# A change to a kernel

A Trainium2 kernel in raw Bass. Each change is traced through the code before it is run; then its result is given, and at the end why.

## The inputs

The reference program's inputs, by name, type and shape:

~~~text
x: float32 [4096, 256]
adj: bool [4096, 4096]
L0_gnn_masked_x: float32 [4096, 256]
L0_gnn_Wlq: float32 [256, 256]
L0_gnn_Wlk: float32 [256, 256]
L0_gnn_Wlv: float32 [256, 256]
L0_gnn_blv: float32 [256]
L0_gnn_Wgq: float32 [256, 256]
L0_gnn_Wgk: float32 [256, 256]
L0_gnn_Wgv: float32 [256, 256]
L0_gnn_bgv: float32 [256]
L0_gnn_Wes: float32 [256, 1]
L0_gnn_Wev: float32 [256, 256]
L0_gnn_bev: float32 [256]
L0_ffn_ln_g: float32 [256]
L0_ffn_ln_b: float32 [256]
L0_ffn_attn_w: float32 [256, 256]
L0_ffn_attn_b: float32 [256]
L0_ffn_gate_w: float32 [8, 256]
L0_ffn_fc1_w: float32 [8, 1024, 256]
L0_ffn_fc1_b: float32 [8, 1024]
L0_ffn_fc2_w: float32 [8, 256, 1024]
L0_ffn_fc2_b: float32 [8, 256]
L0_ffn_next_w: float32 [256, 256]
L0_ffn_next_b: float32 [256]
~~~

## The kernel

This version passes the check below. Parts that the changes do not touch are left out, as marked.

~~~python
import concourse.bass as bass
from concourse import mybir
from contextlib import ExitStack
fp32 = mybir.dt.float32
fp32r = mybir.dt.float32r
uint8 = mybir.dt.uint8
ALU = mybir.AluOpType
ACT = mybir.ActivationFunctionType
AX = mybir.AxisListType
N, D, E, HID = 4096, 256, 8, 1024
P = 128
KD = D // P
# ... lines 13 to 21 left out
WLV, WEV, WATT, WNEXT = range(4)
BLOCKS = E
KT = NT
TILES = BLOCKS * KT
LEAD = 5
LAG = KT + LEAD
# ... lines 28 to 30 left out
VRING = 3
def wait(engine, semaphore, value):
    if isinstance(value, int) and value <= 0:
        return
    engine.wait_ge(semaphore, value)
# ... lines 36 to 42 left out
def gnn_moe_kernel(nc, x, mx, mxT, adj, wlqT, wlkT, wgkT, wgqT, wgv, bgv, wes, wlv, blv, wev, bev,
# ... lines 44 to 51 left out
    whi_dram = scratch("whi_scratch", (P, 4, KD, D))
    wlo_dram = scratch("wlo_scratch", (P, 4, KD, D))
    kt_dram = scratch("kt_scratch", (BLOCKS, P, TG, D))
    ctx = ExitStack()
    with ctx:
# ... lines 57 to 74 left out
        def sem(name):
            return ctx.enter_context(nc.semaphore(name))
        settled = {}
        def settle(engine):
            if engine.engine not in settled:
                settled[engine.engine] = sem(f"settled_{len(settled)}")
            engine.sem_inc(settled[engine.engine], 1)
# ... lines 82 to 111 left out
        v_in = rings("v_in", [P, VRING, 2, 2 * D], fp32r)
# ... lines 113 to 134 left out
        table_in = rings("table_in", [P, 1])
        st6 = rings("st6", [P, TG, 6])
        mv = rings("mv", [P, 2, TG, 2])
        veps = rings("veps", [P, TG])
        mhalf = rings("mhalf", [P, TG])
        rstd = rings("rstd", [P, 2, TG])
        nmr = rings("nmr", [P, 2, TG])
        lng = rings("lng", [P, KD])
        lnb = rings("lnb", [P, KD])
        xsum = rings("xsum", [P, KD, NG])
        xtotal = rings("xtotal", [P, KD])
        def under_slot(first, last):
            return region(slots_at + first * SLOT, slots_at + (last + 1) * SLOT)
        qw = under_slot(15, 15)("qw", [P, KD, D])
        w_all = under_slot(16, 19)("w_all", [P, 4, KD, D])
        w_low = under_slot(20, 23)("w_low", [P, 4, KD, D], fp32r)
        w_high = under_slot(24, 27)("w_high", [P, 4, KD, D], fp32r)
        xg = under_slot(28, 31)("xg", [P, 2, TG, D])
        lnf = under_slot(32, 33)("lnf", [P, TG, D])
        wgv_in = under_slot(34, 34)("wgv_in", [P, KD, D])
        wq_in = under_slot(35, 36)("wq_in", [P, 2, KD, D])
        second = region(q_at + 6 * SLOT, q_at + 8 * SLOT)
        qw_hi = second("qw_hi", [P, KD, D], fp32r)
        qw_lo = second("qw_lo", [P, KD, D], fp32r)
        tops = region(rings_at, q_at)
        wlv0_b = tops("wlv0_b", [P, D])
        blv_row = tops("blv_row", [1, D])
        xbar_c = tops("xbar_c", [P, KD, P])
        ones = tops("ones", [P, P])
        share = tops("share", [P, P])
        before = region(flow_at, uT_at + 4 * SLOT)
        mg_lo = before("mg_lo", [P, 2, KD, CH], fp32r)
        mg_raw = nc.alloc_sbuf_tensor_at("mg_raw", [P, 2, KD, CH], fp32, offset=flow_at)
        mg_hi = before("mg_hi", [P, 2, KD, CH], fp32r)
        vst = before("vst", [P, TG, 2 * D], fp32r)
        before("unused", [P, CH])
        q_out = before("q_out", [P, KD, CH])
        mx0 = before("mx0", [P, TG, D])
        x_in = [sem(f"x_in{i}") for i in range(2)]
        mg_in = [sem(f"mg_in{i}") for i in range(2)]
        wq_loaded, wg_loaded, w_loaded, rows_loaded, wlv_loaded = (
            sem(n) for n in ("wq_loaded", "wg_loaded", "w_loaded", "rows_loaded", "wlv_loaded"))
        ident_ready, consts_ready, ones_ready = sem("ident_ready"), sem("consts_ready"), sem("ones_ready")
        stats_done, mv_ready, veps_ready, rstd_ready, ln_ready = (
            sem(n) for n in ("stats_done", "mv_ready", "veps_ready", "rstd_ready", "ln_ready"))
        nmr_ready, vhi_ready, vlo_ready, v_stored, tr_done, thi_ready, tlo_ready = (
            sem(n) for n in ("nmr_ready", "vhi_ready", "vlo_ready", "v_stored", "tr_done", "thi_ready", "tlo_ready"))
        mhi_ready, mlo_ready, mlo_0_ready, q_done, q_copied, q_stored = (
            sem(n) for n in ("mhi_ready", "mlo_ready", "mlo_0_ready", "q_done", "q_copied", "q_stored"))
        qw_done, qw_ready, qwhi_ready, qwlo_ready, gw_done, gw_ready = (
            sem(n) for n in ("qw_done", "qw_ready", "qwhi_ready", "qwlo_ready", "gw_done", "gw_ready"))
        xtotal_ready, xbar_ready, xbar_added, xbar_fixed, rows_done, attc_done, attg_ready = (
            sem(n) for n in ("xtotal_ready", "xbar_ready", "xbar_added", "xbar_fixed", "rows_done",
                             "attc_done", "attg_ready"))
        wlv_ready, whi_ready, wlo_ready, w_stored, row_ready = (
            sem(n) for n in ("wlv_ready", "whi_ready", "wlo_ready", "w_stored", "row_ready"))
        q0hi_ready, attcol_ready, wes_loaded, mx0_loaded = (sem(n) for n in ("q0hi_ready", "attcol_ready", "wes_loaded", "mx0_loaded"))
        q_loaded = [sem(f"q_loaded{i}") for i in range(2)]
        adj_in = [sem(f"adj_in{i}") for i in range(2)]
        v_loaded = [sem(f"v_loaded{i}") for i in range(VRING)]
        mx_loaded, qhi_ready, qlo_ready = sem("mx_loaded"), sem("qhi_ready"), sem("qlo_ready")
        def load_queries(sp, n):
# ... lines 197 to 204 stand in the diff
            sp.dma_start(mxt[:, :], mx[row:row + P]).then_inc(mx_loaded, 16)
        s_ps = [ps(ctx, f"s_ps{i}") for i in range(3)]
        u_ps = [ps(ctx, f"u_ps{k}") for k in range(KD)]
        kept_ps = ps(ctx, "kept_ps")
        mb_ps = ps(ctx, "mb_ps")
        mt_ps = ps(ctx, "mt_ps")
        tr_ps, q_ps = u_ps, [mb_ps, mt_ps]
        qw_ps, gw_ps, attc_ps = s_ps
        score_done, bias_ready, masked, kept, centred = (
            sem(n) for n in ("score_done", "bias_ready", "masked", "kept", "centred"))
        phi_ready, pall_ready, plo_ready, pv_done = (sem(n) for n in ("phi_ready", "pall_ready", "plo_ready", "pv_done"))
        late_low_ready = sem("late_low_ready")
        turned, local_ready, top_ready, spread_ready, spread_done = (
            sem(n) for n in ("turned", "local_ready", "top_ready", "spread_ready", "spread_done"))
        extra_dotted, extra_topped, gap_ready, extra_exped = (
            sem(n) for n in ("extra_dotted", "extra_topped", "gap_ready", "extra_exped"))
        u0_copied, u1_copied, uhigh_ready, ulow_ready, u_stored = (
            sem(n) for n in ("u0_copied", "u1_copied", "uhigh_ready", "ulow_ready", "u_stored"))
        sum_done, gsum_ready, den_ready, rden_ready, coef_ready, coef_stored = (
            sem(n) for n in ("sum_done", "gsum_ready", "den_ready", "rden_ready", "coef_ready", "coef_stored"))
        STEPS = TILES + LAG
        def ends_block(t):
            x = t - LAG
            return x // KT - 1 if x >= KT and x % KT == 0 else None
        def sum_bank(n):
            return kept_ps if n == BLOCKS - 1 else mt_ps
        LAST = TILES - KT
        FREED = TILES - SLOTS + 3
        def is_late(y):
            return y >= LAST + 4 and y % 3 == 2
        def late_lows(y):
            return sum(is_late(i) for i in range(y))
        def freed(slot):
            return TILES - SLOTS + slot + 4
        def centred_in(t):
            y = t - LAG + AHEAD
            if y < LAST:
                return [y] if y >= 0 else []
            i = y - LAST
            return [z for z in range(LAST + 3 * i // 2, LAST + 3 * (i + 1) // 2) if z < TILES]
        HR = 4
        WLEFT = 3
        xt_ps, vp_ps, ap_ps = s_ps[2], s_ps[0], s_ps[1]
        h_ps, y_ps, zp_ps = [mb_ps, mt_ps], u_ps, kept_ps
        keys = region(lnT_at, slots_at)
        raw = keys("raw", [P, HB, 2 * D])
        e_hi = keys("e_hi", [P, HB, 2 * D], fp32r)
        e_lo = keys("e_lo", [P, HB, 2 * D], fp32r)
        w_hi = keys("w_hi", [P, 4, KD, D], fp32r)
        w_lo = keys("w_lo", [P, 4, KD, D], fp32r)
        early = region(rings_at, flow_at)
        x1_mid = early("x1_mid", [P, TG, D])
        uT_hi = early("uT_hi", [P, KD, CH], fp32r)
        uT_lo = early("uT_lo", [P, KD, CH], fp32r)
        mT = early("mT", [P, KD, CH])
        mT_hi = early("mT_hi", [P, KD, CH], fp32r)
        mx4 = early("mx4", [P, TG, D])
        x4 = early("x4", [P, TG, D])
        nextb_b = early("nextb_b", [P, D])
        oldest = region(slots_at + (SLOTS - 3) * SLOT, rings_at)
        comb = oldest("comb", [P, 2, D])
        res = oldest("res", [P, TG, D])
        spent = region(slots_at, slots_at + (SLOTS - 3) * SLOT)
        resm = spent("resm", [P, 2, D])
        x1_next = spent("x1_next", [P, TG, D])
        kt = spent("kt", [P, TG, D])
        mT_lo = spent("mT_lo", [P, KD, CH], fp32r)
        xf = spent("xf", [P, TG, D])
        xn = spent("xn", [P, TG, D])
        xa = spent("xa", [P, 2, CH])
        nT_hi = spent("nT_hi", [P, KD, RUN], fp32r)
        nT_lo = spent("nT_lo", [P, KD, RUN], fp32r)
        xT_hi = spent("xT_hi", [P, 2, KD, CH], fp32r)
        xT_lo = spent("xT_lo", [P, 2, KD, CH], fp32r)
        h_hi = spent("h_hi", [P, HR, CH], fp32r)
        h_lo = spent("h_lo", [P, HR, CH], fp32r)
        yf = spent("yf", [P, KD, CH])
        flow = region(flow_at, uT_at)
        hf = flow("hf", [P, HR, CH])
        y_hi = flow("y_hi", [P, KD, CH], fp32r)
        y_lo = flow("y_lo", [P, KD, CH], fp32r)
        zt = flow("zt", [P, 2, 2, D])
        zg = flow("zg", [P, 2, 2, D])
        results = region(uT_at, uT_at + 4 * SLOT)
        o4 = results("o4", [P, 2, 2, D])
        x1_here = results("x1_here", [P, TG, D])
# ... lines 291 to 296 stand in the diff
         proj_done, comb_ready, vp_taken, resm_ready, x1_ready) = (sem(n) for n in (
             "ehi_ready", "elo_ready", "mthi_ready", "mtlo_ready", "ktg_ready", "kt_ready", "kt_stored", "kt_loaded",
             "proj_done", "comb_ready", "vp_taken", "resm_ready", "x1_ready"))
        (half_ready, cst_done, cmv_ready, cve_ready, crstd_ready, xn_ready, xf_ready, nt_done, nthi_ready, ntlo_ready,
         att_done, xft_done, xaf_ready, xa_ready, xthi_ready, xtlo_ready) = (sem(n) for n in (
             "half_ready", "cst_done", "cmv_ready", "cve_ready", "crstd_ready", "xn_ready", "xf_ready", "nt_done",
             "nthi_ready", "ntlo_ready", "att_done", "xft_done", "xaf_ready", "xa_ready", "xthi_ready", "xtlo_ready"))
        (fc1_done, gelu_done, hhi_ready, hlo_ready, y_half_done, fc2_done, y_ready, yhi_ready, ylo_ready, z_done, zt_ready, zg_ready,
         o_ready, x1_saved, x1_moved) = (sem(n) for n in (
             "fc1_done", "gelu_done", "hhi_ready", "hlo_ready", "y_half_done", "fc2_done", "y_ready", "yhi_ready", "ylo_ready",
             "z_done", "zt_ready", "zg_ready", "o_ready", "x1_saved", "x1_moved"))
        def last_layer_bank(e, m):
            return h_ps[0] if e == E - 1 and m == 1 else zp_ps
        with nc.Block() as block:
            @block.sync
            def _(sp):
                def load_weights(e, i):
                    wait(sp, elo_ready, 8 * e - 6 + 2 * i)
                    sp.dma_start(raw[:, 2 * i:2 * i + 2], wffn[e, :, 2 * i:2 * i + 2]).then_inc(raw_in[i], 16)
                def load_results(n):
                    sp.dma_start(uT_hi[:, :, :].bitcast(fp32), uhi_dram[n]).then_inc(u_loaded, 16)
                    sp.dma_start(uT_lo[:, :, :].bitcast(fp32), ulo_dram[n]).then_inc(u_loaded, 16)
                    sp.dma_start(coef4[:, :, :], coef_dram[n]).then_inc(u_loaded, 16)
                    sp.dma_start(kt[:, :, :], kt_dram[n]).then_inc(kt_loaded, 16)
                def load_inputs(n):
                    load_turned(n)
                    load_rows(n)
                def load_turned(n):
                    for m in range(2):
                        row = m * (N // 2) + n * RUN
                        sp.dma_start(mT[:, :, m * RUN:(m + 1) * RUN], mxT[:, bass.ds(row, RUN)].rearrange("(k p) q -> p k q", p=P)).then_inc(mt_loaded, 16)
                def load_rows(n):
                    for m in range(2):
                        row = m * (N // 2) + n * RUN
                        tiles = slice(2 * m, 2 * m + 2)
                        sp.dma_start(mx4[:, tiles], mx[bass.ds(row, RUN)].rearrange("(t p) d -> p t d", p=P)).then_inc(x_loaded, 16)
                        sp.dma_start(x4[:, tiles], x[bass.ds(row, RUN)].rearrange("(t p) d -> p t d", p=P)).then_inc(x_loaded, 16)
                def load_tokens(n):
                    wait(sp, x1_ready, 2 * n)
                    load_results(n)
                    load_inputs(n)
                def store(e):
                    for m in range(2):
                        sp.wait_ge(o_ready, 2 * e + m + 1)
                        sp.dma_start(out[bass.ds(m * (N // 2) + e * RUN, RUN)].rearrange("(t p) d -> p t d", p=P),
                                     o4[:, m]).then_inc(out_stored[m], 16)
                def save(n):
                    sp.wait_ge(x1_ready, 2 * n + 2)
                    wait(sp, x1_moved, 16 * n)
                    sp.dma_start(x1_mid[:, :, :], x1_next[:, :, :]).then_inc(x1_saved, 16)
                def first_loads(t):
                    if t == TILES:
                        sp.wait_ge(score_done, TILES)
                        sp.wait_ge(masked, TILES)
                        sp.dma_start(uT_hi[:, :, :].bitcast(fp32), uhi_dram[0]).then_inc(u_loaded, 16)
                    if t == TILES + 1:
                        sp.dma_start(uT_lo[:, :, :].bitcast(fp32), ulo_dram[0]).then_inc(u_loaded, 16)
                        sp.dma_start(coef4[:, :, :], coef_dram[0]).then_inc(u_loaded, 16)
                    if t == TILES + 3:
                        load_turned(0)
                    if t == TILES + 6:
                        sp.wait_ge(pall_ready, freed(4))
                        sp.dma_start(kt[:, :, :], kt_dram[0]).then_inc(kt_loaded, 16)
                    if t == TILES + 5:
                        sp.dma_start(w_hi[:, WLV:WEV + 1].bitcast(fp32), whi_dram[:, WLV:WEV + 1]).then_inc(w_back, 16)
                    if t == TILES + 7:
                        sp.dma_start(w_lo[:, WLV:WEV + 1].bitcast(fp32), wlo_dram[:, WLV:WEV + 1]).then_inc(w_back, 16)
# ... lines 364 to 371 stand in the diff
                        sp.dma_start(w_hi[:, WNEXT].bitcast(fp32), whi_dram[:, WNEXT]).then_inc(w_late, 16)
                        sp.dma_start(w_lo[:, WNEXT].bitcast(fp32), wlo_dram[:, WNEXT]).then_inc(w_late, 16)
                        sp.dma_start(nextb_b[:, :], next_b.partition_broadcast(P)).then_inc(rows_back, 16)
                    if t == TILES + 25:
                        save(0)
                    if t == TILES + 27:
                        load_tokens(1)
                def load_x(g):
                    sp.dma_start(xg[:, g % 2], x[g * CH:(g + 1) * CH].rearrange("(t p) d -> p t d", p=P)).then_inc(x_in[g % 2], 16)
                def load_masked(g):
                    for m in range(2):
                        row = m * (N // 2) + g * RUN
                        sp.dma_start(mg_raw[:, g % 2, :, m * RUN:(m + 1) * RUN],
                                     mxT[:, row:row + RUN].rearrange("(k p) q -> p k q", p=P)).then_inc(mg_in[g % 2], 16)
                def group(g):
                    if g == 0:
                        sp.wait_ge(qw_done, 1)
                        for n, w in enumerate((wgkT, wgqT)):
                            sp.dma_start(wq_in[:, n], kblocks(w)).then_inc(wg_loaded, 16)
                        for n, w in enumerate((wlv, wev, attn_wT, next_wT)):
                            sp.dma_start(w_all[:, n], kblocks(w)).then_inc(w_loaded, 16)
                        sp.dma_start(wlv0_b[:, :], wlv[0].partition_broadcast(P)).then_inc(wlv_loaded, 16)
                        sp.dma_start(blv_row[:, :], blv[None, :]).then_inc(wlv_loaded, 16)
                    if g + 2 < NG:
                        sp.wait_ge(ln_ready, g + 1)
                        load_x(g + 2)
                    if g + 2 < NG:
                        sp.wait_ge(q_done, 2 * g + 2)
                        load_masked(g + 2)
                    if g == 3:
                        sp.wait_ge(wlo_ready, 4)
                        sp.dma_start(whi_dram, w_high[:, :, :, :].bitcast(fp32)).then_inc(w_stored, 16)
                        sp.dma_start(wlo_dram, w_low[:, :, :, :].bitcast(fp32)).then_inc(w_stored, 16)
                    if g == 4:
                        sp.dma_start(wes_b[:, :], wes.partition_broadcast(P)).then_inc(wes_loaded, 16)
                        for m in range(2):
                            sp.dma_start(mx0[:, 2 * m:2 * m + 2],
                                         mx[m * (N // 2):m * (N // 2) + RUN].rearrange("(t p) d -> p t d", p=P)).then_inc(mx0_loaded, 16)
                        sp.dma_start(wgv_in[:, :, :], kblocks(wgv)).then_inc(wg_loaded, 16)
                        for dst, row in ((gv_b, bgv), (bev_b, bev)):
                            sp.dma_start(dst[:, :], row.partition_broadcast(P)).then_inc(rows_loaded, 16)
                    sp.wait_ge(vlo_ready, g + 1)
                    sp.dma_start(v_dram[g * TG:(g + 1) * TG].rearrange("t p c -> p t c"), vst[:, :, :].bitcast(fp32)).then_inc(v_stored, 16)
                    if g > 0:
                        sp.wait_ge(q_copied, 2 * g)
                        sp.dma_start(q_dram[g], q_out[:, :, :]).then_inc(q_stored, 16)
                    if g + 1 > 1:
                        wait(sp, bias_ready, 4 * g)
                        load_adjacency(sp, g + 1)
                load_x(0)
                for n, w in enumerate((wlqT, wlkT)):
                    sp.dma_start(wq_in[:, n], kblocks(w)).then_inc(wq_loaded, 16)
                load_masked(0)
                load_x(1)
                load_masked(1)
                sp.dma_start(lng[:, :], ln_g).then_inc(rows_loaded, 16)
                sp.dma_start(lnb[:, :], ln_b).then_inc(rows_loaded, 16)
                sp.dma_start(attnb_c[:, :], attn_b).then_inc(rows_loaded, 16)
                load_adjacency(sp, 0)
                load_adjacency(sp, 1)
                for g in range(NG):
                    group(g)
                sp.wait_ge(q_stored, 16 * (NG - 1))
                load_queries(sp, 1)
                load_masked_rows(sp, 1, 0)
                sp.wait_ge(v_stored, 16 * NG)
                sp.wait_ge(q_done, 2 * NG)
                for i in range(VRING):
                    load_values(sp, i)
                sp.dma_start(b1_c[:, :], b1).then_inc(b_loaded, 16)
                sp.dma_start(b2_c[:, :], b2).then_inc(b_loaded, 16)
                for t in range(KT, STEPS + 8):
                    n, k = divmod(t, KT)
# ... lines 445 to 454 stand in the diff
                        load_queries(sp, n + 1)
                    if k in (7, 13, 19, 25) and n < BLOCKS:
                        m = 4 * n + (k - 7) // 6 + 1
                        if m < 4 * BLOCKS:
                            sp.wait_ge(extra_dotted, 2 * m)
                            load_masked_rows(sp, m // 4, m % 4)
                    ended = ends_block(t - 3)
                    if ended is not None:
                        sp.wait_ge(ulow_ready, 2 * ended + 2)
                        sp.dma_start(uhi_dram[ended], uT_high[:, :, :].bitcast(fp32)).then_inc(u_stored, 16)
                        sp.dma_start(ulo_dram[ended], uT_low[:, :, :].bitcast(fp32)).then_inc(u_stored, 16)
                    ended = ends_block(t - 6)
                    if ended is not None:
                        sp.wait_ge(coef_ready, 3 * ended + 3)
                        sp.dma_start(coef_dram[ended], coefs[:, 0:3]).then_inc(coef_stored, 16)
                    ended = ends_block(t - 20)
                    if ended is not None and ended < BLOCKS - 1:
                        sp.wait_ge(kt_ready, 4 * ended + 4)
                        sp.dma_start(kt_dram[ended], kt_out[:, :, :]).then_inc(kt_stored, 16)
                for i in range(4):
                    load_weights(1, i)
                for e in range(E + 1):
                    if e + 2 < E:
                        load_tokens(e + 2)
                    if e > 0:
                        store(e - 1)
                    if e < E:
                        sp.wait_ge(x1_saved, 16 * e + 16)
                        if e == 0:
                            sp.wait_ge(kt_ready, 4 * BLOCKS)
                            sp.dma_start(kt_dram[BLOCKS - 1], kt_out[:, :, :]).then_inc(kt_stored, 16)
                            sp.wait_ge(kt_stored, 16 * BLOCKS)
                            sp.wait_ge(u_stored, 32 * BLOCKS)
                        wait(sp, o_ready, 2 * e)
                        sp.dma_start(x1_here[:, :, :], x1_mid[:, :, :]).then_inc(x1_moved, 16)
                    if e + 1 < E:
                        save(e + 1)
                    if e + 2 < E:
                        for i in range(4):
                            load_weights(e + 2, i)
                sp.wait_ge(w_stored, 32)
                sp.wait_ge(u_stored, 32 * BLOCKS)
                sp.wait_ge(coef_stored, 16 * BLOCKS)
                for m in range(2):
                    sp.wait_ge(out_stored[m], 16 * E)
            @block.gpsimd
            def _(pool):
                def bias_of(t):
                    if t % 4 == 0:
                        g = t // 4
                        pool.wait_ge(adj_in[g % 2], 16 * (g // 2) + 16)
                    wait(pool, masked, t - 1)
                    nc.gpsimd.tensor_scalar(bias[:, t % 2], adj8[:, t // 4 % 2, t % 4 * CH:(t % 4 + 1) * CH], -MASKED, MASKED,
                                            ALU.mult, ALU.add).then_inc(bias_ready, 1)
                def low_weight(y):
                    pool.wait_ge(phi_ready, y + 1)
                    pool.wait_ge(pall_ready, y + 1)
                    wait(pool, pv_done, y - 1)
                    nc.gpsimd.tensor_tensor(out=p_lo[:, y % 2], in0=p_all[:, y % 2], in1=p_hi[:, y % 3].bitcast(fp32),
                                            op=ALU.subtract).then_inc(plo_ready, 1)
                def low_queries(n, k):
                    pool.wait_ge(qhi_ready, n)
# ... lines 517 to 563 left out
                def low_weight_matrix(n):
                    pool.wait_ge(whi_ready, n + 1)
                    w = (WEV, WNEXT, WLV, WATT)[n]
# ... lines 567 to 604 left out
                for t in range(KT, STEPS):
                    n, k = divmod(t, KT)
                    if t > 0 and t + 1 < TILES:
                        bias_of(t + 1)
                    y = t - LAG + AHEAD
                    if 0 <= y < TILES and not is_late(y):
# ... lines 611 to 617 left out
                    beside(t - LAG - LAST)
# ... lines 619 to 645 left out
            def _(dve):
# ... lines 647 to 702 left out
                def take_second(n):
                    dve.wait_ge(pv_done, KT * n + KT)
# ... lines 705 to 721 left out
                def late_low(y):
                    dve.wait_ge(phi_ready, y + 1)
                    dve.wait_ge(pall_ready, y + 1)
                    wait(dve, pv_done, y - 1)
# ... lines 726 to 937 left out
                for t in range(KT, STEPS):
# ... lines 939 to 942 left out
                    y = t - LAG + AHEAD - 1
                    if 0 <= y < TILES and is_late(y):
# ... lines 945 to 949 left out
                    if t < TILES:
# ... lines 951 to 964 left out
                    beside(t - LAG - LAST)
# ... lines 966 to 976 left out
            def _(act):
                def exponentials(y):
                    act.wait_ge(centred, y + 1)
                    wait(act, pv_done, y - 2)
# ... lines 981 to 990 left out
                def take_first(n):
                    act.wait_ge(pv_done, KT * n + KT)
# ... lines 993 to 1100 left out
                        high(y_hi[:, k], yf[:, k], yhi_ready)
                def normalise(g):
                    act.wait_ge(nmr_ready, g + 1)
                    act.wait_ge(ones_ready, 1)
                    wait(act, tr_done, 2 * g)
                    wait(act, vlo_ready, g)
                    for j in range(TG):
                        last = nc.scalar.activation(lnf[:, j, 1:D], xg[:, g % 2, j, 1:D], ACT.Identity, scale=rstd[:, g % 2, j:j + 1],
                                                    bias=nmr[:, g % 2, j:j + 1])
                    last.then_inc(ln_ready, 1)
                def high_masked_group(g):
                    act.wait_ge(mg_in[g % 2], 32 * (g // 2) + 32)
                    wait(act, q_done, 2 * g - 2)
                    nc.scalar.activation(mg_hi[:, g % 2], mg_raw[:, g % 2], ACT.Copy).then_inc(mhi_ready, 1)
                def high_weight_matrix(w):
                    nc.scalar.activation(w_high[:, w], w_all[:, w], ACT.Copy).then_inc(whi_ready, 1)
                normalise(0)
                high_masked_group(0)
                act.wait_ge(qw_ready, 2)
                nc.scalar.activation(qw_hi[:, :, :], qw[:, :, :], ACT.Copy).then_inc(qwhi_ready, 1)
                for g in range(NG):
                    act.wait_ge(ln_ready, g + 1)
                    wait(act, v_stored, 16 * g)
                    nc.scalar.activation(vst[:, :, 0:D], lnf[:, :, :], ACT.Copy).then_inc(vhi_ready, 1)
                    for k in range(KD):
                        act.wait_ge(tr_done, 2 * g + k + 1)
                        nc.scalar.activation(lnT_hi[:, k, g * CH:(g + 1) * CH], tr_ps[k][:, :], ACT.Copy,
                                             accum_out=xsum[:, k, g:g + 1]).then_inc(thi_ready, 1)
                    if g == 0:
                        for k in range(KD):
                            act.wait_ge(q_done, k + 1)
                            nc.scalar.activation(q_hi[:, 0, k], q_ps[k][:, :], ACT.Copy).then_inc(q0hi_ready, 1)
                    if g + 1 < NG:
                        normalise(g + 1)
                        high_masked_group(g + 1)
                    if g == 0:
                        act.wait_ge(w_loaded, 64)
                        high_weight_matrix(WEV)
                        high_weight_matrix(WNEXT)
                        act.wait_ge(gw_done, 1)
                        nc.scalar.activation(wq_in[:, 0], gw_ps[:, :].rearrange("p (k n) -> p k n", k=KD), ACT.Copy).then_inc(gw_ready, 1)
                    if g == 1:
                        act.wait_ge(rows_loaded, 16 * 3)
                        act.wait_ge(attc_done, 1)
                        for k in range(KD):
                            nc.scalar.activation(w_all[:, WATT, k], w_all[:, WATT, k], ACT.Copy,
                                                 scale=lng[:, k:k + 1]).then_inc(attg_ready, 1)
                        act.wait_ge(wlv_ready, 3)
                        high_weight_matrix(WLV)
                        act.wait_ge(attg_ready, 2)
                        high_weight_matrix(WATT)
                    if g > 0:
                        wait(act, q_stored, 16 * (g - 1))
                        for k in range(KD):
                            act.wait_ge(q_done, 2 * g + k + 1)
                            nc.scalar.activation(q_out[:, k, :], q_ps[k][:, :], ACT.Copy).then_inc(q_copied, 1)
                high_queries(1)
                for t in range(KT, STEPS):
                    n, k = divmod(t, KT)
                    ended = ends_block(t)
                    if ended is not None:
                        take_first(ended)
# ... lines 1163 to 1168 stand in the diff
                        high_queries(n + 1)
                    ended = ends_block(t - 1)
                    if ended is not None:
                        high_result(ended)
                    ended = ends_block(t - 14)
                    if ended is not None:
                        scaled_rows(ended)
                    beside(t - LAG - LAST)
                nc.scalar.activation(table_in[:, :], ident[:, 0:1], ACT.Gelu)
                take_first(BLOCKS - 1)
                high_weights(0, 3)
                high_weights(0, 4)
                act.wait_ge(b_loaded, 32)
                for e in range(E):
                    expert(e)
                for m in range(2):
                    last_gelu(E - 1, m)
            @block.tensor
            def _(pe):
                def score(t):
                    n, k = divmod(t, KT)
                    if k == 0:
                        pe.wait_ge(qlo_ready, 2 * n + 2)
                    wait(pe, masked, t - 2)
                    ks = slice(k * P, (k + 1) * P)
                    split_product(nc, s_ps[t % 3][:, :], [(lnT_hi[:, d, ks], lnT_lo[:, d, ks]) for d in range(KD)],
                                  [(q_hi[:, n % 2, d], q_lo[:, n % 2, d]) for d in range(KD)]).then_inc(score_done, 1)
                def weigh(x):
                    n, k = divmod(x, KT)
                    i = x // 2
                    if k == 0:
                        wait(pe, u0_copied, n)
                        wait(pe, u1_copied, n)
                    if x % 2 == 0:
                        pe.wait_ge(v_loaded[i % VRING], 16 * (i // VRING) + 16)
                    pe.wait_ge(phi_ready, x + 1)
                    for d in range(KD):
                        for part in range(2):
                            at = part * D + d * P
                            nc.tensor.matmul(u_ps[d][:, :], v_in[:, i % VRING, x % 2, at:at + P], p_hi[:, x % 3],
                                             start=k == 0 and part == 0, stop=False)
                    if is_late(x):
                        pe.wait_ge(late_low_ready, late_lows(x + 1))
                    else:
                        pe.wait_ge(plo_ready, x + 1 - late_lows(x + 1))
                    for d in range(KD):
                        last = nc.tensor.matmul(u_ps[d][:, :], v_in[:, i % VRING, x % 2, d * P:(d + 1) * P], p_lo[:, x % 2],
                                                start=False, stop=k == LASTS)
                    last.then_inc(pv_done, 1)
                def turn_tops(n):
                    pe.wait_ge(kept, LASTS * n + LASTS)
                    if n == 0:
                        pe.wait_ge(row_ready, 2)
                    wait(pe, den_ready, n - 1)
                    for j in range(TG):
                        last = nc.tensor.transpose(mt_ps[:, j * P:(j + 1) * P], top_keys[:, j * P:(j + 1) * P], ident[:, :])
                    last.then_inc(turned, 1)
                def spread_tops(n):
                    pe.wait_ge(spread_ready, n + 1)
                    wait(pe, centred, KT * n)
                    for j in range(TG):
                        last = nc.tensor.transpose(mb_ps[:, j * P:(j + 1) * P], top_spread[:, j], ident[:, :])
                    last.then_inc(spread_done, 1)
                def add_up(n):
                    pe.wait_ge(u0_copied, n + 1)
                    pe.wait_ge(top_ready, min(n + 2, BLOCKS))
                    for j in range(TG):
                        last = nc.tensor.matmul(sum_bank(n)[:, j:j + 1], uT[0:1, 0, j * P:(j + 1) * P], ident[0:1, 0:1], start=True, stop=True)
                    last.then_inc(sum_done, 1)
                def parts(hi, lo, index, what):
                    return [(hi[:, index, k, what], lo[:, index, k, what]) for k in range(KD)]
                def project(n, tt):
                    if n == tt == 0:
                        pe.wait_ge(masked, TILES)
                        pe.wait_ge(w_back, 32)
                    if tt == 0:
                        pe.wait_ge(u_loaded, 48 * n + 48)
                        pe.wait_ge(mtlo_ready, n + 1)
                        wait(pe, xtlo_ready, 2 * n)
                    elif tt == 1:
                        wait(pe, xtlo_ready, 2 * n - 1)
                    else:
                        pe.wait_ge(vp_taken, 4 * n + tt - 1)
                    ts = slice(tt * P, (tt + 1) * P)
                    bank = (vp_ps, ap_ps)[tt % 2]
                    split_product(nc, bank[:, 0:D], [(uT_hi[:, k, ts], uT_lo[:, k, ts]) for k in range(KD)],
                                  parts(w_hi, w_lo, WLV, slice(None)))
                    split_product(nc, bank[:, D:2 * D], [(mT_hi[:, k, ts], mT_lo[:, k, ts]) for k in range(KD)],
                                  parts(w_hi, w_lo, WEV, slice(None))).then_inc(proj_done, 1)
                def turn(bank, tiles, q):
                    for k in range(KD):
                        for s in range(2):
                            last = nc.tensor.transpose(bank[:, k * RUN + s * P:k * RUN + (s + 1) * P],
                                                       tiles[:, 2 * q + s, k * P:(k + 1) * P], ident[:, :])
                    return last
                def turn_normed(n, q):
                    pe.wait_ge(xn_ready, 4 * n + 2 * q + 2)
                    if q == 0:
                        wait(pe, xaf_ready, 4 * n)
                    else:
                        pe.wait_ge(ntlo_ready, 2 * n + 1)
                    turn(xt_ps, xn, q).then_inc(nt_done, 1)
                def turn_first(n, q):
                    pe.wait_ge(xf_ready, 4 * n + 2 * q + 2)
                    if q == 0:
                        pe.wait_ge(vp_taken, 4 * n + 3)
                    else:
                        pe.wait_ge(ntlo_ready, 2 * n + 2)
# ... lines 1277 to 1283 stand in the diff
                    else:
                        pe.wait_ge(xaf_ready, 4 * n + 2)
                    for m in range(KD):
                        ms = slice(m * P, (m + 1) * P)
                        last = split_product(nc, (ap_ps, vp_ps)[q][:, m * RUN:(m + 1) * RUN], parts(w_hi, w_lo, WATT, ms),
                                             [(nT_hi[:, k], nT_lo[:, k]) for k in range(KD)])
                    last.then_inc(att_done, 1)
                def first_layer(e, j):
                    pe.wait_ge(elo_ready, 8 * e + j + 1)
                    if j == 0:
                        pe.wait_ge(xtlo_ready, 2 * e + 2)
                    if e == 0 and j == 0:
                        pe.wait_ge(centred, TILES)
                    if e == 0 and j == 1:
                        pe.wait_ge(den_ready, BLOCKS - 1)
                    wait(pe, gelu_done, 8 * e + j - 1)
                    split_product(nc, h_ps[j % 2][:, :],
                                  [(e_hi[:, j, k * P:(k + 1) * P], e_lo[:, j, k * P:(k + 1) * P]) for k in range(KD)],
                                  [(xT_hi[:, e % 2, k], xT_lo[:, e % 2, k]) for k in range(KD)]).then_inc(fc1_done, 1)
                def second_layer(e, j):
                    pe.wait_ge(hlo_ready, 8 * e + j + 1)
                    if j == 0:
                        wait(pe, y_ready, 2 * e)
                    for k in range(KD):
                        ks = slice(D + k * P, D + (k + 1) * P)
                        last = split_product(nc, y_ps[k][:, :], [(e_hi[:, j, ks], e_lo[:, j, ks])],
                                             [(h_hi[:, j % HR], h_lo[:, j % HR])], start=j == 0, stop=j == HB - 1)
                        if j == HB - 1 and k == 0:
                            last.then_inc(y_half_done, 1)
                    last.then_inc(fc2_done, 1)
                def last_layer(e, m):
                    if m == 0:
                        pe.wait_ge(ylo_ready, 2 * e + 2)
                    if e == m == 0:
                        pe.wait_ge(w_late, 32)
                    bank = last_layer_bank(e, m)
                    if bank is zp_ps:
                        wait(pe, zt_ready, 4 * e + 2 * m)
                    for s in range(2):
                        ts = slice((2 * m + s) * P, (2 * m + s + 1) * P)
                        last = split_product(nc, bank[:, s * D:(s + 1) * D],
                                             [(y_hi[:, k, ts], y_lo[:, k, ts]) for k in range(KD)],
                                             parts(w_hi, w_lo, WNEXT, slice(None)))
                    last.then_inc(z_done, 1)
                def beside(i):
                    if i == 8:
                        project(0, 0)
                        project(0, 1)
                    if i == 9:
                        project(0, 2)
                        project(0, 3)
                    if i == 16:
                        turn_normed(0, 0)
                    if i == 17:
                        turn_first(0, 0)
                    if i == 19:
                        attend(0, 0)
                        turn_normed(0, 1)
                    if i == 23:
                        attend(0, 1)
                        turn_first(0, 1)
                def expert(e):
# ... lines 1346 to 1397 left out
                for g in range(NG + 1):
# ... lines 1399 to 1401 left out
                    if g == 0:
# ... lines 1403 to 1409 left out
                        for m in range(KD):
                            for k in range(KD):
                                last = nc.tensor.matmul(attc_ps[:, m:m + 1], w_all[:, WATT, k, m * P:(m + 1) * P], lnb[:, k:k + 1],
# ... lines 1413 to 1439 left out
                for t in range(KT, STEPS):
                    n, k = divmod(t, KT)
                    if t < TILES:
# ... lines 1443 to 1447 left out
                    if t >= LAG:
                        weigh(t - LAG)
# ... lines 1450 to 1452 left out
                    beside(t - LAG - LAST)
# ... lines 1454 to 1487 left out
~~~

## The check

Each version is built for the chip and then run in the instruction-level simulator with its race detector on. The run must end, and the outputs must be finite and agree with the reference within bounds. A version can fail by a data race, a semaphore race, a deadlock, NaN or inf, wrong values, a read of memory that it has not written, or a refusal by the build. The simulator fills memory that was never written with NaN and refuses most reads of bytes that still belong to an earlier tile.

## Change 1, to the kernel above

~~~diff
--- before.py
+++ after.py
@@ -197,8 +197,8 @@
             sp.dma_start(q_raw[:, n % 2], q_dram[n]).then_inc(q_loaded[n % 2], 16)
         def load_adjacency(sp, g):
             sp.dma_start(adj8[:, g % 2], adj[g // (KT // 4), g % (KT // 4)]).then_inc(adj_in[g % 2], 16)
-        def load_values(sp, i):
-            sp.dma_start(v_in[:, i % VRING].bitcast(fp32),
+        def load_values(engine, i):
+            engine.dma_start(v_in[:, i % VRING].bitcast(fp32),
                          v_dram[2 * i % KT:2 * i % KT + 2].rearrange("t p c -> p t c")).then_inc(v_loaded[i % VRING], 16)
         def load_masked_rows(sp, n, j):
             row = j // 2 * (N // 2) + n * RUN + j % 2 * P
@@ -291,6 +291,7 @@
         u_loaded, mt_loaded, x_loaded, b_loaded, w_back, rows_back = (
             sem(n) for n in ("u_loaded", "mt_loaded", "x_loaded", "b_loaded", "w_back", "rows_back"))
         w_late = sem("w_late")
+        w_att_back = sem("w_att_back")
         raw_in = [sem(f"raw_in{i}") for i in range(4)]
         out_stored = [sem(f"out_stored{i}") for i in range(2)]
         (ehi_ready, elo_ready, mthi_ready, mtlo_ready, ktg_ready, kt_ready, kt_stored, kt_loaded,
@@ -364,8 +365,8 @@
                     if t == TILES + 9:
                         load_rows(0)
                     if t == TILES + 13:
-                        sp.dma_start(w_hi[:, WATT].bitcast(fp32), whi_dram[:, WATT]).then_inc(w_back, 16)
-                        sp.dma_start(w_lo[:, WATT].bitcast(fp32), wlo_dram[:, WATT]).then_inc(w_back, 16)
+                        sp.dma_start(w_hi[:, WATT].bitcast(fp32), whi_dram[:, WATT]).then_inc(w_att_back, 16)
+                        sp.dma_start(w_lo[:, WATT].bitcast(fp32), wlo_dram[:, WATT]).then_inc(w_att_back, 16)
                     if t in (TILES + 15, TILES + 17, TILES + 19, TILES + 21):
                         load_weights(0, (t - TILES - 15) // 2)
                     if t == TILES + 23:
@@ -445,10 +446,6 @@
                     if t % 4 == 0 and 2 <= t // 4 + 1 < TILES // 4:
                         sp.wait_ge(bias_ready, t)
                         load_adjacency(sp, t // 4 + 1)
-                    i = (t - LAG + 4) // 2
-                    if (t - LAG) % 2 == 0 and VRING <= i < TILES // 2:
-                        sp.wait_ge(pv_done, 2 * i - 4)
-                        load_values(sp, i)
                     first_loads(t)
                     if k == 1 and 1 <= n < BLOCKS - 1:
                         sp.wait_ge(score_done, KT * n)
@@ -1163,6 +1160,10 @@
                     y = t - LAG + AHEAD
                     if 0 <= y < TILES:
                         exponentials(y)
+                    i = (t - LAG + 4) // 2
+                    if (t - LAG) % 2 == 0 and VRING <= i < TILES // 2:
+                        act.wait_ge(pv_done, 2 * i - 4)
+                        load_values(act, i)
                     if n > 0 and k == 5 and n <= BLOCKS:
                         extra_weights(n - 1)
                     if k == 9 and n + 1 < BLOCKS:
@@ -1277,7 +1278,7 @@
                     turn((vp_ps, xt_ps)[q], xf, q).then_inc(xft_done, 1)
                 def attend(n, q):
                     if n == q == 0:
-                        pe.wait_ge(w_back, 64)
+                        pe.wait_ge(w_att_back, 32)
                     pe.wait_ge(ntlo_ready, 2 * n + q + 1)
                     if q == 0:
                         pe.wait_ge(vp_taken, 4 * n + 4)
~~~

### Trace

**1. The hunks, in order.**
- `load_values(sp, i)` becomes `load_values(engine, i)`. It fills `v_in[:, i % VRING]` from `v_dram` and increments `v_loaded[i % VRING]` by 16.
- One semaphore, `w_att_back`, is added.
- The two WATT loads, at sync step TILES+13, increment `w_att_back` instead of `w_back`.
- The sync loop loses `wait_ge(pv_done, 2 * i - 4)` and its `load_values`.
- The scalar loop gains both, after `exponentials(y)` and before `extra_weights`, `high_queries` and `beside`.
- `attend(0, 0)` waits `w_att_back` 32 instead of `w_back` 64.

**2. Are the same indices loaded?** KT = N/P = 32, TILES = 256, LAG = 37, STEPS = 293. The scalar loop runs t = 32..292. The condition needs t odd with 3 <= i < 128. First trip: t = 39, i = (2+4)//2 = 3. Middle: t = 137, i = 52. Last: t = 287, i = 127. At t = 37, i = 2 is rejected; at t = 289, i = 128 is rejected. The sync queue still loads i = 0, 1, 2 before its loop. All 128 pairs are loaded once, and 287 lies inside the shorter scalar range.

**3. Is a ring slot overwritten too early?** Load i = 3 writes slot 0, which held tiles 0 and 1. The wait is `pv_done` >= 2, after weigh(1). For i = 52 the slot held pair 49, tiles 98 and 99, and the wait is 100. For i = 127 it held pair 124, tiles 248 and 249, and the wait is 250. `pv_done` sits on the last matmul of `weigh`, so the slot has been read. The line `act.wait_ge(pv_done, 2 * i - 4)` closes the slot reuse.

**4. Is the DRAM source written, and is `v_loaded` sound with two issuing queues?** Sync waits `v_stored` 16*NG before loads 0..2. The scalar queue's first load needs `pv_done` 2, which needs `weigh(0)` past `v_loaded[0]` >= 16, which comes after that wait. So `v_dram` is complete. The second increment of `v_loaded[0]` comes after PE has met the first. At i = 52, slot 1, PE needs 16*(17+1) = 288; load 55 on that slot is issued only after `pv_done` 106, when PE has passed that wait. No foreign increment can meet it. The two issuing queues are ordered by semaphores and not by queue position, as the Trainium skill's DMA engine page requires.

**5. Is the operand legal on the scalar queue?** The copy is DRAM to SBUF with `bitcast(fp32)`, hence no cast, no transpose and no accumulate. The DMA engine page states that plain DMAs from ACT use the hardware generator, as those from SP do. Printed semaphores come to about 150 with the new one, against the 256 on the core, of which some are reserved.

**6. Can the new scalar wait close a cycle?** At scalar step t it needs `pv_done` >= 2i-4 = t-LAG, so `weigh(t-LAG-1)`, which PE issues in its step t-1.
- At t = 39 that is weigh(1). It needs `phi_ready` 2, from an exponential already issued, since y = t-LAG+AHEAD runs ahead for positive AHEAD. It needs `v_loaded[0]` from sync.
- `exponentials` already waits `pv_done` >= y-2 = t-LAG+AHEAD-2. AHEAD's value is left out; at 2 the added wait repeats that one, and at 1 it is one tile stricter.
- Block edge, x = 32, t = 69: `take_first(0)` precedes on the same queue, already waits `pv_done` 32, and the new wait asks the same 32.

**7. The tail, where PE also runs `beside`.** LAST = 224, and PE's `project(0, 0)` comes at t = 269, after weigh(232). Scalar t = 271 asks for 234, that is weigh(233) at PE t = 270, so the two projections of t = 269 must get through. They need `w_back` 32, `u_loaded` 48 and `mtlo_ready` 1. The scalar `beside` of t = 270 and earlier has been issued by then. Scalar t = 273 asks for weigh(235), behind `project(0, 3)` and `vp_taken` 2. The lines that raise `mtlo_ready` and `vp_taken` are left out. The printed pieces show no wait on a later scalar step, and the existing exponential wait imposes nearly the same condition.

**8. What did the removed sync wait also pace?** It held sync at t = 257 until `pv_done` 220, at 261 until 224, at 269 until 232. Now sync can run ahead, so each early load needs its own guard.
- At TILES, `score_done` and `masked` 256 are still waited. `w_hi`, `w_lo` and `raw` lie in `keys = region(lnT_at, slots_at)`, whose score readers are then finished.
- `kt` lies in score slots and keeps `pall_ready` >= `freed(4)`.
- `save(0)` keeps `x1_ready` 2, and `load_tokens(1)` keeps its wait on it.
- `uT_hi`, `uT_lo`, `mT`, `mx4`, `x4` and `nextb_b` lie in `region(rings_at, flow_at)`. The earlier tenants are allocated in left-out lines; the query buffers scored by PE are covered by `score_done`.

Some pacing remains: at t = 264, ended = 6, sync waits `ulow_ready` 14, which follows `take_first(6)` and `pv_done` 224. That holds back `load_rows(0)` at 265. At 267 `coef_ready` 21 holds back the WATT, raw and WNEXT loads.

**9. Do scratch reads still follow scratch writes?** `uhi_dram[0]` is stored at t = 72 and loaded at 256 with no printed `u_stored` wait in between. The removed wait counted matmuls and not stores. The protection of `uT_high` reuse is in left-out lines, and sync's later `ulow_ready` waits remain. Nothing printed shows that order being lost.

**10. Does the weight semaphore need the split?** With sync unpaced, the WATT loads could add to `w_back` while PE's `w_back` 32 wait is still open. Now only the WLV..WEV pair raises it, to exactly 32. `w_att_back` gets exactly 32 from two loads, and `attend(0, 0)` waits 32. Every WATT read in `attend` follows that wait. No printed line waits `w_back` 64 any more.

**11. Do other waits become ambiguous?** `u_loaded` 48 needs all three first loads, and the next set waits `x1_ready` 2, which is after projection. `raw_in[i]` has one load per expert, with reloads guarded by `elo_ready`. `adj_in` and `mx_loaded` keep `bias_ready` and `extra_dotted`.

**12. Weighing.** The ring move keeps its count, guard and order, and the semaphore split removes the one printed ambiguity that the move brings. The remaining risk is a left-out tenant of the early region read after `masked` 256, or a left-out scalar `beside` dependency. The riskiest new access is the scalar queue's DMA into `v_in`, closed by `act.wait_ge(pv_done, 2 * i - 4)`. The forecast is a pass.

Verdict before the run: it passes the check (chance of passing: 79 in 100).

### Result

The version passed the check.

## Why change 1 passed

A near version failed with a semaphore race:

~~~text
SemaphoreRace: PE (I-13462) waits for semaphore $196 w_back >= 32, which can be met by SP (I-496) (incremented it to 16), SP (I-499) (incremented it to 32) and also by SP (I-509) (incremented it to 48), SP (I-510) (incremented it to 64): on hardware the wait may pass after either.
~~~

From that version to this one:

~~~diff
--- before.py
+++ after.py
@@ -292,4 +292,5 @@
             sem(n) for n in ("u_loaded", "mt_loaded", "x_loaded", "b_loaded", "w_back", "rows_back"))
         w_late = sem("w_late")
+        w_att_back = sem("w_att_back")
         raw_in = [sem(f"raw_in{i}") for i in range(4)]
         out_stored = [sem(f"out_stored{i}") for i in range(2)]
@@ -365,6 +366,6 @@
                         load_rows(0)
                     if t == TILES + 13:
-                        sp.dma_start(w_hi[:, WATT].bitcast(fp32), whi_dram[:, WATT]).then_inc(w_back, 16)
-                        sp.dma_start(w_lo[:, WATT].bitcast(fp32), wlo_dram[:, WATT]).then_inc(w_back, 16)
+                        sp.dma_start(w_hi[:, WATT].bitcast(fp32), whi_dram[:, WATT]).then_inc(w_att_back, 16)
+                        sp.dma_start(w_lo[:, WATT].bitcast(fp32), wlo_dram[:, WATT]).then_inc(w_att_back, 16)
                     if t in (TILES + 15, TILES + 17, TILES + 19, TILES + 21):
                         load_weights(0, (t - TILES - 15) // 2)
@@ -1278,5 +1279,5 @@
                 def attend(n, q):
                     if n == q == 0:
-                        pe.wait_ge(w_back, 64)
+                        pe.wait_ge(w_att_back, 32)
                     pe.wait_ge(ntlo_ready, 2 * n + q + 1)
                     if q == 0:
~~~

The riskiest points are the reused slots of `v_in` and the counts sync reaches earlier. For the slots, `act.wait_ge(pv_done, 2 * i - 4)` moved with the load. At i = 52 it asks for 100, when tiles 98 and 99 in slot 1 have been read.

For the counts, sync lost its `pv_done` waits (232 at t = 269). It may issue the WATT loads at `TILES + 13` before the tensor engine has passed its `w_back` 32 wait in `project(0, 0)`, and no printed sync line waits for the two increments which that wait counts. The near version kept those loads on `w_back`. Its message says that PE's wait for 32, met by I-496 and I-499, can also be met by I-509 and I-510: the two WATT loads, since the printed sync code raises `w_back` only four times and these are the third and fourth. Here they raise `w_att_back`, so only the WLV to WEV pair can bring `w_back` to 32.

The rule comes from the message. The DMA engines page supports it: DMAs in flight that share a semaphore can fill each other's count.

In the original kernel the loads shared `w_back` and passed. Sync's pacing did not strictly protect them by the printed lines: 232 is reached by `weigh(231)`, while PE's wait follows `weigh(232)`.

The trace in hindsight. Step 10 decided it: it names the `w_back` 32 wait and the WATT increments that unpaced sync could add, the pair in the near version's message. Step 3 closes the ring reuse; its waits 2, 100 and 250 recount correctly.

Step 6 rested on an unprinted `AHEAD`. Step 7 rested on unseen lines that raise `mtlo_ready` and `vp_taken`, and steps 8 and 9 on left-out tenants and on the unseen guard of `uT_high`. The pass settles those doubts for the simulator; a chip was not run.

To carry over. When DMA loads move to another queue together with their wait, check which later increments on the old queue that wait paced, and whether, on a semaphore shared by two load stages, the later stage's increments are now ordered neither after the earlier stage's wait nor after the increments it counts.
